# A change to a kernel

A Trainium2 kernel in raw Bass. Each change is traced through the code before it is run; then its result is given, and at the end why.

## The inputs

The reference program's inputs, by name, type and shape:

~~~text
x: float32 [32, 128, 128]
ctx_2048: float32 [32, 128, 256]
itok_Bx1_68_817: int32 [32, 1]
g_xattn: float32 [1]
g_ffn: float32 [1]
L0_xattn_b: float32 [128]
L0_ffn_wi: float32 [512, 128]
L0_ffn_bi: float32 [512]
L0_ffn_wo: float32 [128, 512]
L0_ffn_bo: float32 [128]
L0_ffn_lora_A: float32 [8, 16, 128]
L0_ffn_lora_B: float32 [8, 512, 16]
L0_ffn_gate_w: float32 [8, 128]
L0_ffn_gate_b: float32 [8]
~~~

## The kernel

This version passes the check below. Parts that the changes do not touch are left out, as marked.

~~~python
from contextlib import ExitStack
import concourse.bass as bass
from concourse import mybir
ALU = mybir.AluOpType
ACT = mybir.ActivationFunctionType
AX = mybir.AxisListType
F32 = mybir.dt.float32
F32R = mybir.dt.float32r
BF16 = mybir.dt.bfloat16
I32 = mybir.dt.int32
MASK = -1.0e12
EPS = 1.0e-5
QPART = [0, 0, 1, 1, 0, 2]
KPART = [0, 1, 0, 1, 2, 0]
STEP = 8
BIAS_ROW = 6
MAX_ROW = 7
PARTS = 3
def flamingo(nc, x, ctx, seq_len, g_xattn, g_ffn, b, wi, bi, wo, bo, lora_a, lora_b, gate_w, gate_b, out):
    B, S, D = x.shape
    H = 16
    DH = D // H
    F = wi.shape[0]
    E, R, _ = lora_a.shape
    FC = F // 128
    PAIRS = B // 2
    QUADS = B // 4
    SLOTS = 4
    HP = H // 2
    ROWS = 2 * DH
    CH = 4
    G = 4
# ... lines 33 to 38 stand in the diff
            return es.enter_context(nc.sbuf_tensor(name, shape, dt))
        def psum(name, shape, dt):
            return es.enter_context(nc.psum_tensor(name, shape, dt))
        def sem(name):
            return es.enter_context(nc.semaphore(name))
        X = sb("X", [128, B, D], F32)
        KV = sb("KV", [128, B, 2 * D], F32)
        ident = sb("ident", [128, 128], F32)
        identb = sb("identb", [128, 128], BF16)
        onesb = sb("onesb", [ROWS, 512], BF16)
        zerosb = sb("zerosb", [ROWS, 512], BF16)
        half_neg = sb("half_neg", [128, B], F32)
        seq_row = sb("seq_row", [128, B], I32)
        qscale = sb("qscale", [128, B], F32)
        gates = sb("gates", [128, 2], F32)
        tanh_g = sb("tanh_g", [128, 2], F32)
        seq_col = sb("seq_col", [B, 1], I32)
        seq_colf = sb("seq_colf", [B, 1], F32)
        key_id = sb("key_id", [B, S], F32)
        b_rows = sb("b_rows", [B, S], F32)
        mask_rows = sb("mask_rows", [B, S], F32)
        bias_rows = sb("bias_rows", [B, S], F32)
# ... lines 61 to 67 stand in the diff
        veps = sb("veps", [128, B], F32)
        rstd = sb("rstd", [128, B], F32)
        qmul = sb("qmul", [128, B], F32)
        qadd = sb("qadd", [128, B], F32)
        xhat = sb("xhat", [128, 2, 2, D], F32)
        kperm = sb("kperm", [128, 2, 2, D], F32)
        full = sb("full", [128, 512], F32)
        rest = sb("rest", [128, 2, 512], F32)
        part = sb("part", [128, 2, 2 * PARTS, 512], BF16)
# ... lines 77 to 84 left out
        o_norm = sb("o_norm", [128, 2, CH, G, DH], F32)
        wi_in = sb("wi_in", [128, FC, D], F32)
        wo_in = sb("wo_in", [128, FC * 128], F32)
        b_in = sb("b_in", [128, FC, E, R], F32)
        a_in = sb("a_in", [128, D], F32)
        gw_in = sb("gw_in", [E, D], F32)
# ... lines 91 to 99 left out
        bo_rows = sb("bo_rows", [128, D], F32)
        shift = sb("shift", [128, D], F32)
        gb_rows = sb("gb_rows", [128, E], F32)
        first = sb("first", [128, E], F32)
# ... lines 104 to 121 left out
        stack = lent.enter_context(nc.sbuf_tensor("stack", [128, SLOTS, HP, 1024], BF16))
        lent.close()
        xhat2 = sb("xhat2", [128, GT, D], F32)
# ... lines 125 to 128 left out
        base = sb("base", [128, GT, D], F32)
        h1 = sb("h1", [128, FC, 512], F32)
        hsum = sb("hsum", [128, FC, 512], F32)
        res = sb("res", [128, 2, GT, D], F32)
        bank = [psum(f"bank{i}", [128, 512], F32) for i in range(7)]
        bank_max = psum("bank_max", [128, 1024], BF16)
        sc1 = bank[0:2]
        sc2 = bank[2:4]
        o_acc, qk_t, o_t = bank[4:7]
        bank_out = bank_max[:, :].bitcast(F32)
        s_x = [sem(f"s_x{i}") for i in range(QUADS + 1)]
        s_kv = [sem(f"s_kv{i}") for i in range(QUADS + 1)]
        s_seq = sem("s_seq")
        s_col = sem("s_col")
        s_b = sem("s_b")
        s_gates = sem("s_gates")
        s_w = sem("s_w")
        s_pool_const = sem("s_pool_const")
        s_dve_const = sem("s_dve_const")
        s_bias = sem("s_bias")
        s_place = sem("s_place")
        s_lineT = sem("s_lineT")
# ... lines 151 to 156 stand in the diff
        s_wTc = sem("s_wTc")
        s_shift = sem("s_shift")
        s_stat = sem("s_stat")
# ... lines 160 to 171 left out
        s_t2 = sem("s_t2")
        s_t3 = sem("s_t3")
        s_stack = [sem(f"s_stack{i}") for i in range(2 * SLOTS)]
# ... lines 175 to 211 left out
        LEAD = 3
        WEIGHTS_AT = PAIRS - LEAD
        BATCHES = [(0, 2), (2, 4), (4, 8), (8, 12)] + [(n, n + 4) for n in range(12, B, 4)]
        NNORM = 5
        NMS = 4
        NST2 = 10
# ... lines 218 to 224 stand in the diff
            BN_AT += [2 * lo + k + 1 for k in range(hi - lo)]
        BN_AT += [2 * n + 1 for n in range(12, B)]
        UNITS1 = (2, 0, 3, 1)
# ... lines 228 to 231 left out
        def pair_part(i, p):
            return part[:, (p // 2) % 2, i:i + PARTS + 1:PARTS, 256 * (p % 2):256 * (p % 2) + 256]
        def transposed(p):
            return (qk_t, bank[2], bank[3])[p] if p < LEAD else qk_t
        def batch_of(n):
# ... lines 237 to 242 stand in the diff
            at = (c * G + g) * 32
            return vpad[:, n % 2, at:at + 32]
        def v_column(c):
            return (DH + 1) * c if c < CH - 1 else 0
        def chunk_bank(i):
            return bank[2 + i % 3]
        def ug_bank(t):
            return bank[t // 2]
        def bank_cols(t):
            return t[:, :].rearrange("p (j k) -> p j k", j=G)
        block = es.enter_context(nc.Block())
        @block.sync
# ... lines 255 to 260 stand in the diff
            def load_x(k):
                lo, hi = BATCHES[k]
                sp.dma_start(X[:, lo:hi, :], x_t[:, lo:hi, :]).then_inc(s_x[k], 16)
            def rows(s, r, lo, hi):
                return stack[r:r + STEP * (ROWS - 1) + 1:STEP, s, :, lo:hi]
            def fixed_rows(s):
                ones = onesb[:, None, :].to_broadcast([ROWS, HP, 512])
                sp.dma_start(rows(s, BIAS_ROW, 0, 512), ones).then_inc(s_fixed[s], 16)
                sp.dma_start(rows(s, MAX_ROW, 512, 1024), ones).then_inc(s_fixed[s], 16)
            def clear_max(Q):
                if Q >= SLOTS:
                    sp.wait_ge(s_sc2, 4 * CH * (Q - SLOTS + 1))
# ... lines 273 to 294 stand in the diff
                for c in range(FC):
                    sp.dma_start(b_in[:, c, :, :],
                                 lora_b[:, c * 128:(c + 1) * 128, :].rearrange("e p r -> p e r")).then_inc(s_w, 16)
                sp.dma_start(a_in[:, :], lora_a.rearrange("e r d -> (e r) d")).then_inc(s_w, 16)
                sp.dma_start(gw_in[:, :], gate_w).then_inc(s_w, 16)
                with nc.allow_non_contiguous_dma(reason="512 biases to columns, once"):
# ... lines 301 to 325 stand in the diff
                        load_kv(q // 2 + 4)
                    if q // 2 + 5 < len(BATCHES):
                        load_x(q // 2 + 5)
                if LEAD <= q + 3 < PAIRS:
                    if (q + 3) % 2 == 0:
                        clear_max((q + 3) // 2)
                        bias_to_stack((q + 3) // 2)
                    for i in range(PARTS):
                        pair_to_stack(q + 3, i)
                if q in (0, 2):
                    fixed_rows(2 + q // 2)
                if q == 9:
                    load_weights()
            for g in range(GROUPS):
                sp.wait_ge(s_fin, NFIN * (g + 1))
                sp.dma_start(out.rearrange("b s d -> s b d")[:, GT * g:GT * g + GT, :],
                             res[:, g % 2, :, :]).then_inc(s_out[g % 2], 16)
            sp.wait_ge(s_out[0], 16 * (GROUPS // 2))
            sp.wait_ge(s_out[1], 16 * (GROUPS // 2))
        @block.gpsimd
        def _(pool):
            pool.memset(half_neg[:, :], -0.5).then_inc(s_pow, 1)
            pool.memset(ident[:, :], 0.0).then_inc(s_pool_const, 1)
# ... lines 349 to 357 stand in the diff
                pool.wait_ge(s_place, 1)
                pool.affine_select(out=pattern[:, :].rearrange("p (i a m) -> p i a m", i=PARTS, a=2),
                                   in_=pattern[:, :].rearrange("p (i a m) -> p i a m", i=PARTS, a=2),
# ... lines 361 to 372 stand in the diff
                                   ALU.mult).then_inc(s_bias, 1)
                pool.wait_ge(s_bias, 2)
                pool.wait_ge(s_b, 16)
                pool.tensor_tensor(bias_rows[:, :], mask_rows[:, :], b_rows[:, :], ALU.add).then_inc(s_bias, 1)
            def bias_split():
                pool.wait_ge(s_bias, 3)
                pool.tensor_copy(bias_part[:, 0, :], bias_rows[:, :]).then_inc(s_bias, 1)
                pool.wait_ge(s_bias, 4)
                pool.tensor_tensor(bias_rest[:, :], bias_rows[:, :], bias_part[:, 0, :], ALU.subtract).then_inc(s_bias, 1)
                pool.wait_ge(s_bias, 5)
                pool.tensor_copy(bias_part[:, 1, :], bias_rest[:, :]).then_inc(s_bias, 1)
                pool.wait_ge(s_bias, 6)
                pool.tensor_tensor(bias_part[:, 2, :], bias_rest[:, :], bias_part[:, 1, :], ALU.subtract).then_inc(s_bias, 1)
            def ones_beside_v():
                pool.memset(vpad[:, :, :], 0.0).then_inc(s_pool_const, 1)
                pool.wait_ge(s_pool_const, POOL_CONSTS + 1)
                for s in range(2):
                    for c in range(CH):
                        for g in range(G):
                            at = (c * G + g) * 32 + v_column(c) + DH
                            last = pool.memset(vpad[:, s, at:at + 1], 1.0)
                        last.then_inc(s_vpad, 1)
            def power(k):
                lo, hi = BATCHES[k]
                pool.wait_ge(s_var, k + 1)
                pool.tensor_tensor(rstd[:, lo:hi], veps[:, lo:hi], half_neg[:, lo:hi], ALU.pow).then_inc(s_pow, 1)
            def permute_k(p):
                pool.wait_ge(s_kv[batch_of(2 * p)], 16)
                pool.wait_ge(s_qkT, p - 1)
                for i in range(2):
                    pool.tensor_copy(kperm[:, p % 2, i, :].rearrange("p (a d h) -> p a d h", a=2, d=DH),
                                     KV[:, 2 * p + i, 0:D].rearrange("p (a h d) -> p a d h", a=2, d=DH)
                                     ).then_inc(s_kperm, 1)
            def normalise(p):
                pool.wait_ge(s_add, batch_of(2 * p) - 1)
                pool.wait_ge(s_qkT, p - 1)
                for i in range(2):
                    pool.tensor_scalar(xhat[:, p % 2, i, :].rearrange("p (a d h) -> p a d h", a=2, d=DH),
                                       X[:, 2 * p + i, :].rearrange("p (a h d) -> p a d h", a=2, d=DH),
# ... lines 412 to 418 stand in the diff
                    pool.wait_ge(s_vpad, 2 * CH)
                v = KV[:, n, D:2 * D].rearrange("p (c g d) -> p c g d", c=CH, g=G)
                dst = vpad[:, n % 2, :].rearrange("p (c w) -> p c w", c=CH)[:, 0:CH - 1, 0:128]
                pool.tensor_copy(dst.rearrange("p c (g w) -> p c g w", g=G)[:, :, :, 0:DH],
                                 v[:, 0:CH - 1, :, :]).then_inc(s_vpad, 1)
                dst = vpad[:, n % 2, 128 * (CH - 1):128 * CH].rearrange("p (g w) -> p g w", g=G)
                pool.tensor_copy(dst[:, :, 0:DH], v[:, CH - 1, :, :]).then_inc(s_vpad, 1)
            def first_rest(p):
                pool.wait_ge(s_full, p - LEAD + 1)
                pool.wait_ge(s_t2, p)
                pool.wait_ge(s_t3, p)
                pool.tensor_tensor(halves(rest[:, p % 2, :]), halves(full[:, :]), pair_part(0, p),
                                   ALU.subtract).then_inc(s_rest, 1)
            def third_part(p):
                pool.wait_ge(s_t2, p + 1)
                pool.tensor_tensor(pair_part(2, p), halves(rest[:, p % 2, :]), pair_part(1, p),
                                   ALU.subtract).then_inc(s_t3, 1)
# ... lines 436 to 463 left out
            def make_base(g):
# ... lines 465 to 469 left out
                pool.tensor_tensor(base[:, :, :], gate[:, g % 2, :, None].to_broadcast([128, GT, D]),
                                   shift[:, None, :].to_broadcast([128, GT, D]), ALU.mult).then_inc(s_gated, 1)
                pool.wait_ge(s_gated, g + 1)
# ... lines 473 to 483 stand in the diff
            normalise(LEAD)
            pool.wait_ge(s_pool_const, 6)
            pool.affine_select(out=identb[:, :], in_=identb[:, :], compare_op=ALU.not_equal, fill=1.0, base=0,
                               pattern=[[-1, 128]], channel_multiplier=1).then_inc(s_pool_const, 1)
            power(3)
            ones_beside_v()
            pool.iota(first[:, :], pattern=[[-1, E]], base=E, channel_multiplier=0,
                      allow_small_or_imprecise_dtypes=True).then_inc(s_pool_const, 1)
# ... lines 492 to 497 stand in the diff
                    rsqrt2(0)
                if 0 <= 2 * q - 3 < B:
# ... lines 500 to 512 stand in the diff
                if q == WEIGHTS_AT + 1:
                    weight_low(wiT, wi_part, 2)
                if q == WEIGHTS_AT + 2:
                    weight_low(bT, b_part, 5)
                if q == PAIRS + 1:
                    rsqrt2(2)
                    x_low(0)
            for g in range(GROUPS):
                if g + 3 < GROUPS:
                    rsqrt2(g + 3)
                if g + 1 < GROUPS:
                    x_low(g + 1)
# ... lines 525 to 545 stand in the diff
                    act.wait_ge(s_qkT, p - 1)
                for i in range(2):
                    act.activation(kperm[:, p % 2, i, :].rearrange("p (a d h) -> p a d h", a=2, d=DH),
                                   KV[:, 2 * p + i, 0:D].rearrange("p (a h d) -> p a d h", a=2, d=DH),
                                   ACT.Copy).then_inc(s_kperm0, 1)
            def copy_weights(i):
                dst = (wiT, woT, bT)[i][:, :, :].rearrange("p c f -> p (c f)") if i < 3 else agT[:, :]
                act.wait_ge(s_wT, i + 1)
                act.activation(dst, qk_t[:, 0:dst.shape[1]], ACT.Copy).then_inc(s_wTc, 1)
                if i in (0, 2):
                    hi = (wi_part, None, b_part)[i][:, 0, :, :].rearrange("p c f -> p (c f)")
                    act.activation(hi, qk_t[:, :], ACT.Copy).then_inc(s_wTc, 1)
            def first_part(p):
                act.wait_ge(s_qkT, p + 1)
                if p >= 4:
                    act.wait_ge(s_stack[(p - 4) % len(s_stack)], stack_done(p - 4))
                act.activation(pair_part(0, p), halves(transposed(p)[:, :]), ACT.Copy).then_inc(s_t1, 1)
            def float_copy(p):
                act.wait_ge(s_rest, p)
                act.activation(full[:, :], qk_t[:, :], ACT.Copy).then_inc(s_full, 1)
            def second_part(p):
                act.wait_ge(s_rest, p + 1)
                act.activation(pair_part(1, p), halves(rest[:, p % 2, :]), ACT.Copy).then_inc(s_t2, 1)
# ... lines 569 to 574 left out
            def copy_o(n):
# ... lines 576 to 578 left out
                act.activation(o_rows[:, n % 2, :], o_acc[:, 0:256], ACT.Copy).then_inc(s_oc, 1)
            def copy_max(p):
                act.wait_ge(s_mT, p + 1)
                if p >= 2:
                    act.wait_ge(s_maxrow[(p - 2) % 4], 16 * ((p - 2) // 4 + 1))
                act.activation(max_rows[:, p % 2, :], bank_max[:, 0:256], ACT.Copy).then_inc(s_mTc, 1)
            def max_to_stack(p):
                act.wait_ge(s_mTc, p + 1)
                c0 = 256 * (p % 2)
                act.dma_start(stack[MAX_ROW:MAX_ROW + STEP * (ROWS - 1) + 1:STEP, (p // 2) % SLOTS, :, c0:c0 + 256],
                              max_rows[:, p % 2, :]).then_inc(s_maxrow[p % 4], 16)
# ... lines 590 to 597 left out
            def copy_xT(g):
# ... lines 599 to 602 left out
                act.activation(xT[:, g % 2, :], qk_t[:, :], ACT.Copy).then_inc(s_xTc, 1)
            def x_high(g):
# ... lines 605 to 607 left out
                act.activation(x_part[:, g % 2, 0, :], xT[:, g % 2, :], ACT.Copy).then_inc(s_x_hi, 1)
# ... lines 609 to 611 left out
            def copy_uT(g):
                for i, src in enumerate((qk_t, o_t)):
# ... lines 614 to 616 left out
                    act.activation(u_part[:, i, 0, :], src[:, :], ACT.Copy).then_inc(s_uTc, 1)
# ... lines 618 to 622 left out
                act.activation(h1[:, c, :], chunk_bank(i)[:, :], ACT.Relu,
                               bias=bi_col[:, c:c + 1]).then_inc(s_h1, 1)
            permute_k(0)
# ... lines 626 to 640 stand in the diff
                    for c in range(CH):
                        if 0 <= n < B:
                            exps(n, c)
# ... lines 644 to 660 stand in the diff
                        if at == (0, 0, 3):
                            normalise(0)
                        if at == (0, 1, 2):
# ... lines 664 to 692 left out
        def _(pe):
            pe.wait_ge(s_pool_const, 2)
            def transpose_weights(k):
                if k == 0:
                    pe.wait_ge(s_w, 16 * 11)
                    pe.wait_ge(s_full, PAIRS - LEAD)
                else:
                    pe.wait_ge(s_wTc, (2, 3, 5, 6)[k - 1])
                if k == 3:
                    pe.transpose(qk_t[:, 0:128], a_in[:, :], ident[:, :])
                    mm = pe.transpose(qk_t[:, 128:UW], gw_in[:, :], ident[0:E, 0:E])
                elif k == 4:
                    pe.wait_ge(s_shift, 2)
                    for c in range(FC):
                        mm = pe.matmul(qk_t[:, 0:D], bi_wide[:, c, :], woT[:, c, :], start=(c == 0), stop=(c == FC - 1))
                else:
                    for c in range(FC):
                        src = (wi_in[:, c, :], wo_in[:, c * 128:(c + 1) * 128],
                               b_in[:, c, :, :].rearrange("p e r -> p (e r)"))[k]
                        mm = pe.transpose(qk_t[:, c * 128:(c + 1) * 128], src, ident[:, :])
                mm.then_inc(s_wT, 1)
            def transpose_k(p):
                if p < LEAD:
                    pe.wait_ge(s_kperm0, 2 * (p + 1))
                else:
                    pe.wait_ge(s_kperm, 2 * (p - LEAD + 1))
                    pe.wait_ge(s_rest, LEAD)
                    if p > LEAD:
                        pe.wait_ge(s_full, p - LEAD)
                for i in range(2):
                    pe.transpose(transposed(p)[:, 256 + i * 128:256 + (i + 1) * 128], kperm[:, p % 2, i, :], ident[:, :])
            def transpose_q(p):
                if p < LEAD:
                    pe.wait_ge(s_xhat0, 2 * (p + 1))
                else:
                    pe.wait_ge(s_xhat, 2 * (p - LEAD + 1))
# ... lines 729 to 741 stand in the diff
                if first:
# ... lines 743 to 749 stand in the diff
                if second:
                    k, p = CH * n + c, n // 2
                    if c == 0 and n % 2 == 0:
                        pe.wait_ge(s_maxrow[p % 4], 16 * (p // 4 + 1))
                    if k == 0:
                        pe.wait_ge(s_rest, LEAD)
                    if k >= 2:
                        pe.wait_ge(s_exp, k - 1)
                for j in range(G):
                    if first:
                        (at, h0), q0 = score_rows(UNITS1[c]), (m % 4) * 128
                        mm = pe.matmul(sc1[i % 2][:, j * 128:(j + 1) * 128], stack[at, s, h0 + j, q0:q0 + 128],
                                       stack[at, s, h0 + j, 512 + q0:640 + q0], start=True, stop=True)
                        if j == G - 1:
                            mm.then_inc(s_sc1, 1)
                    if second:
                        (at, h0), q0, t = score_rows(UNITS2[c]), (n % 4) * 128, (n // 4) % SLOTS
                        mm = pe.matmul(sc2[k % 2][:, j * 128:(j + 1) * 128], stack[at, t, h0 + j, 512 + q0:640 + q0],
                                       stack[at, t, h0 + j, q0:q0 + 128], start=True, stop=True)
                        if j == G - 1:
                            mm.then_inc(s_sc2, 1)
            def transpose_max(p):
                pe.wait_ge(s_msplit, NMS * (p + 1))
                if p == 0:
                    pe.wait_ge(s_pool_const, POOL_CONSTS)
                else:
                    pe.wait_ge(s_mTc, p)
                for i in range(2):
                    mm = pe.transpose(bank_max[:, i * 128:(i + 1) * 128], max_part[:, p % 2, i, :], identb[:, :])
                mm.then_inc(s_mT, 1)
            def weigh_v(n, c):
                i = CH * n + c
                if c == 0:
                    pe.wait_ge(s_vpad, 2 * CH + 2 * (n + 1))
# ... lines 784 to 790 stand in the diff
                    mm = pe.matmul(o_acc[32 * j:32 * j + 32, c0:c0 + 128], v_window(n, UNITS2[c], j),
                                   probs[:, i % 4, j * 128:(j + 1) * 128], start=(c in (0, CH - 1)),
                                   stop=(c >= CH - 2))
                mm.then_inc(s_pv, 1)
            def transpose_o(n):
# ... lines 796 to 798 left out
                for i in range(2):
                    mm = pe.transpose(o_t[:, i * 128:(i + 1) * 128], o_rows[:, n % 2, i * 128:(i + 1) * 128], ident[:, :])
                mm.then_inc(s_oT, 1)
            def transpose_x(g):
# ... lines 803 to 809 left out
                for t in range(GT):
                    mm = pe.transpose(qk_t[:, t * 128:(t + 1) * 128], xhat2[:, t, :], ident[:, :])
                mm.then_inc(s_xT, 1)
            def lora_and_gates(g):
# ... lines 814 to 818 left out
                for t in range(GT):
                    c0 = (t % 2) * UW
                    mm = pe.matmul(ug_bank(t)[:, c0:c0 + UW], xT[:, g % 2, t * 128:(t + 1) * 128], agT[:, :],
                                   start=True, stop=True)
                mm.then_inc(s_ug, 1)
            def transpose_u(g):
                for i, dst in enumerate((qk_t, o_t)):
# ... lines 826 to 832 left out
                    for t in range(GT):
                        mm = pe.transpose(dst[:, t * 128:(t + 1) * 128],
                                          u[:, i, t, :, :].rearrange("p e r -> p (e r)"), ident[:, :])
                    mm.then_inc(s_uT, 1)
            def three(dst, w, v, start, stop, closed=False):
                for k, (a, b) in enumerate(((0, 0), (0, 1), (1, 0))):
                    mm = pe.matmul(dst, w[a], v[b], start=(start and k == 0), stop=(closed or (stop and k == 2)),
                                   skip_group_check=closed)
                return mm
# ... lines 842 to 860 left out
            def out_weights(g):
# ... lines 862 to 864 left out
                for t in range(GT):
                    for c in range(FC):
                        mm = pe.matmul(bank_out[:, t * 128:(t + 1) * 128], hsum[:, c, t * 128:(t + 1) * 128], woT[:, c, :],
                                       start=(c == 0), stop=(c == FC - 1))
                mm.then_inc(s_o, 1)
            def behind(j):
                if 0 <= j < CH * B:
                    weigh_v(j // CH, j % CH)
# ... lines 873 to 880 stand in the diff
                    for c in range(CH):
                        if c == 3:
                            behind(CH * n)
                        scores(m, n, c)
                        if i == 0:
                            if c == 0 and LEAD <= q + 3 < PAIRS:
                                transpose_k(q + 3)
                            if c == 2 and LEAD <= q + 3 < PAIRS:
                                transpose_q(q + 3)
                        if c == 3 and 0 <= n - 1 < B:
# ... lines 891 to 897 stand in the diff
                        at = (q - PAIRS, i, c)
                        if at == (0, 1, 1):
# ... lines 900 to 924 left out
        def _(dve):
            def stats_of(n):
                dve.wait_ge(s_x[batch_of(n)], 16)
# ... lines 928 to 931 left out
            def variances(k):
                lo, hi = BATCHES[k]
                dve.wait_ge(s_stat, 2 * hi)
                dve.tensor_scalar(veps[:, lo:hi], mv[:, lo:hi, 1], EPS, None, ALU.add).then_inc(s_var, 1)
            def scale(k):
                lo, hi = BATCHES[k]
# ... lines 938 to 940 left out
                dve.tensor_tensor(qmul[:, lo:hi], rstd[:, lo:hi], qscale[:, lo:hi], ALU.mult).then_inc(s_scale, 1)
                if k >= 2:
                    dve.wait_ge(s_scale, k + 1)
                    dve.scalar_tensor_tensor(out=qadd[:, lo:hi], in0=mv[:, lo:hi, 0], scalar=-1.0, in1=qmul[:, lo:hi],
                                             op0=ALU.mult, op1=ALU.mult).then_inc(s_add, 1)
            def moments_of(k):
                lo, hi = BATCHES[k]
                for n in range(lo, hi):
                    stats_of(n)
                for n in range(lo, hi):
                    aggregate(n)
                variances(k)
            def normalise(p):
# ... lines 954 to 956 left out
                for i in range(2):
                    n = 2 * p + i
                    dve.tensor_scalar(xhat[:, p % 2, i, :].rearrange("p (a d h) -> p a d h", a=2, d=DH),
                                      X[:, n, :].rearrange("p (a h d) -> p a d h", a=2, d=DH),
                                      mv[:, n, 0:1], qmul[:, n:n + 1], ALU.subtract, ALU.mult).then_inc(s_xhat0, 1)
            def first_rest(p):
                dve.wait_ge(s_t1, p + 1)
                if p >= 2:
                    dve.wait_ge(s_t2, p - 1)
                    dve.wait_ge(s_t3, p - 1)
                dve.tensor_tensor(halves(rest[:, p % 2, :]), halves(transposed(p)[:, :]), pair_part(0, p),
                                  ALU.subtract).then_inc(s_rest, 1)
            def third_part(p):
# ... lines 970 to 978 stand in the diff
            scale(0)
            normalise(0)
            moments_of(1)
            first_rest(0)
            scale(1)
            normalise(1)
            third_part(0)
            first_rest(1)
            moments_of(2)
            third_part(1)
            scale(2)
            normalise(2)
            moments_of(3)
# ... lines 992 to 997 stand in the diff
                if n % 2 == 0 and c == 0 and p >= 2:
                    dve.wait_ge(s_msplit, NMS * (p - 2) + 2)
# ... lines 1000 to 1002 left out
            def add_attention(n, step):
# ... lines 1004 to 1010 left out
                if step == 0:
                    dve.wait_ge(s_oT, n + 1)
                    dve.reciprocal(rs[:, 0:C3, :], sums[:, :, :, DH]).then_inc(s_norm, 1)
                elif step == 1:
                    dve.reciprocal(rs[:, C3, :], z[:, :, DH]).then_inc(s_norm, 1)
                elif step == 2:
                    dve.wait_ge(s_norm, o + 2)
                    dve.tensor_tensor(on[:, 0:C3, :, :], sums[:, :, :, 0:DH],
                                      rs[:, 0:C3, :, None].to_broadcast([128, C3, G, DH]), ALU.mult).then_inc(s_norm, 1)
                    dve.tensor_tensor(on[:, C3, :, :], z[:, :, 0:DH],
                                      rs[:, C3, :, None].to_broadcast([128, G, DH]), ALU.mult).then_inc(s_norm, 1)
                else:
                    if n == 0:
                        dve.wait_ge(s_tanh, 1)
                    dve.wait_ge(s_norm, o + 4)
                    dve.scalar_tensor_tensor(out=X[:, n, :], in0=on.rearrange("p c g d -> p (c g d)"),
                                             scalar=tanh_g[:, 0:1], in1=X[:, n, :], op0=ALU.mult,
# ... lines 1028 to 1051 left out
            def gates_shift(g):
                dve.wait_ge(s_ug, g + 1)
                if g == 0:
                    dve.wait_ge(s_pool_const, POOL_CONSTS + 2)
# ... lines 1056 to 1093 left out
            def gates_end(g):
# ... lines 1095 to 1099 left out
                gate_step(dve.tensor_scalar(gate[:, g % 2, :], lsum[:, :], tanh_g[:, 1:2], None, ALU.mult))
            def mask_u(g):
# ... lines 1102 to 1104 left out
                for k, m in enumerate((hot[:, 0, :, :], hot_diff[:, :, :])):
                    for i in range(2):
                        for_tiles = ug_bank(2 * i)[:, 0:2 * UW].rearrange("p (t w) -> p t w", t=2)[:, :, 0:E * R]
                        dve.tensor_tensor(u[:, k, 2 * i:2 * i + 2, :, :],
                                          for_tiles.rearrange("p t (e r) -> p t e r", e=E),
                                          m[:, 2 * i:2 * i + 2, :, None].to_broadcast([128, 2, E, R]),
# ... lines 1111 to 1130 left out
            for q in range(PAIRS + 3):
                for i in range(2):
                    m, n = 2 * q + i, 2 * (q - 2) + i
                    for c in range(CH):
# ... lines 1135 to 1137 left out
                        if c < 3 and 0 <= o < B:
                            if c == 0:
                                add_attention(o, 0)
                                add_attention(o, 1)
# ... lines 1142 to 1148 stand in the diff
                                variances(later // 4 + 1)
                        if (i, c) == (0, 0) and q % 2 == 0 and q >= 2 and q // 2 + 3 < len(BATCHES):
                            scale(q // 2 + 3)
                        at = (q - PAIRS, i, c)
# ... lines 1153 to 1178 left out
                        if (q, i, c) == (WEIGHTS_AT, 0, 3):
                            dve.wait_ge(s_w, 16 * 11)
                            dve.tensor_scalar(nbi_col[:, :], bi_col[:, :], -1.0, None, ALU.mult).then_inc(s_shift, 1)
                            dve.tensor_copy(bi_wide[:, :, :],
                                            bi_col[:, :, None].to_broadcast([128, FC, 128])).then_inc(s_shift, 1)
                        if (q, i, c) == (WEIGHTS_AT + 2, 1, 0):
                            dve.wait_ge(s_wT, 5)
                            dve.scalar_tensor_tensor(out=shift[:, :], in0=bo_rows[:, :], scalar=2.0, in1=qk_t[:, 0:D],
# ... lines 1187 to 1240 left out
~~~

## The check

Each version is built for the chip and then run in the instruction-level simulator with its race detector on. The run must end, and the outputs must be finite and agree with the reference within bounds. A version can fail by a data race, a semaphore race, a deadlock, NaN or inf, wrong values, a read of memory that it has not written, or a refusal by the build. The simulator fills memory that was never written with NaN and refuses most reads of bytes that still belong to an earlier tile. The race detector takes semaphore waits and drains, with what follows from them, as order. Queue order serves between TensorE's matmuls and transposes, except in the row-tile case below; on another engine it does not order a compute instruction's write after an earlier compute instruction's read, whatever the distance. It also counts as data races, when nothing orders them, two engines on one PSUM bank and 32-partition quadrant, reads included; two matmuls from different row tiles of one tiling mode into one bank and quadrant; and two Pool instructions in which different Q7 cores both read or both write the same 16 partitions, the cores being counted from each operand's start partition. A wait on an engine's compute instruction covers its earlier compute instructions. Most reads of SBUF or PSUM bytes last written under another tensor's name are refused, padding included.

## Change 1, to the kernel above

~~~diff
--- before.py
+++ after.py
@@ -33,6 +33,7 @@
     GT = 4
     GROUPS = B // GT
     UW = E * R + E
+    LINES = 2
     es = ExitStack()
     with es:
         def sb(name, shape, dt):
@@ -61,7 +62,7 @@
         bias_rest = sb("bias_rest", [B, S], F32)
         bias_part = sb("bias_part", [B, PARTS, S], BF16)
         bias_line = sb("bias_line", [ROWS, B * S], BF16)
-        place = sb("place", [B, 4, PARTS * ROWS], BF16)
+        place = sb("place", [B, 4 * LINES, PARTS * ROWS], BF16)
         pattern = sb("pattern", [B, PARTS * ROWS], BF16)
         stats = sb("stats", [128, B, 6], F32)
         mv = sb("mv", [128, B, 2], F32)
@@ -151,6 +152,8 @@
         s_line = sem("s_line")
         s_lines = sem("s_lines")
         s_blank = sem("s_blank")
+        s_ones = sem("s_ones")
+        s_v = [sem("s_v0"), sem("s_v1")]
         s_fixed = [sem(f"s_fixed{i}") for i in range(SLOTS)]
         s_tanh = sem("s_tanh")
         s_wT = sem("s_wT")
@@ -218,7 +221,8 @@
         NGATE = 21
         NFIN = GT
         POOL_CONSTS = 7
-        ZEROS = 5
+        ZEROS = 3
+        ONES_LINE = 5
         ONES = 1.0 + 16256 / 8388608
         BN_AT = []
         for lo, hi in BATCHES[:4]:
@@ -237,6 +241,15 @@
             return [n < hi for lo, hi in BATCHES].index(True)
         def stack_done(p):
             return 16 * (len(QPART) + (2 if p % 2 == 0 else 0)) * (p // (2 * SLOTS) + 1)
+        def slot_words(s):
+            return stack[:, s, :, :].rearrange("p h c -> p (h c)").bitcast(F32)
+        def residues(i):
+            return [r for r in range(len(QPART)) if max(QPART[r], KPART[r]) == i]
+        def products(p, r):
+            s, t, c0 = (p // 2) % SLOTS, (p // 2) % 2, 256 * (p % 2)
+            dst = stack[r:r + STEP * (ROWS - 1) + 1:STEP, s, :, :].rearrange("p h (s c) -> p h s c", s=2)
+            first, step = QPART[r], PARTS + KPART[r] - QPART[r]
+            return dst[:, :, :, c0:c0 + 256], part[:, t, first:first + step + 1:step, c0:c0 + 256]
         def halves(t):
             return t.rearrange("p (s c) -> p s c", s=2)
         def v_window(n, c, g):
@@ -255,6 +268,11 @@
         def _(sp):
             ctx_t = ctx.rearrange("b s d -> s b d")
             x_t = x.rearrange("b s d -> s b d")
+            def load_k(k):
+                lo, hi = BATCHES[k]
+                sp.dma_start(KV[:, lo:hi, 0:D], ctx_t[:, lo:hi, 0:D]).then_inc(s_kv[k], 16)
+            def load_v(lo, hi):
+                sp.dma_start(KV[:, lo:hi, D:2 * D], ctx_t[:, lo:hi, D:2 * D]).then_inc(s_v[0 if lo == 0 else 1], 16)
             def load_kv(k):
                 lo, hi = BATCHES[k]
                 sp.dma_start(KV[:, lo:hi, :], ctx_t[:, lo:hi, :]).then_inc(s_kv[k], 16)
@@ -273,22 +291,17 @@
                 sp.dma_start(rows(Q % SLOTS, MAX_ROW, 0, 512),
                              zerosb[:, None, :].to_broadcast([ROWS, HP, 512])).then_inc(s_stack[2 * Q % len(s_stack)], 16)
             def bias_to_stack(Q):
-                if Q == 0:
-                    sp.wait_ge(s_line, 1)
-                if Q == 1:
+                if Q < LINES:
+                    sp.wait_ge(s_line, Q + 1)
+                if Q == LINES:
                     sp.wait_ge(s_lines, 16 * 2 * PARTS)
                 sp.dma_start(rows(Q % SLOTS, BIAS_ROW, 512, 1024),
                              bias_line[:, None, 512 * Q:512 * Q + 512].to_broadcast([ROWS, HP, 512])
                              ).then_inc(s_stack[2 * Q % len(s_stack)], 16)
             def pair_to_stack(p, i):
-                s, t, c0 = (p // 2) % SLOTS, (p // 2) % 2, 256 * (p % 2)
                 sp.wait_ge((s_t1, s_t2, s_t3)[i], p + 1)
-                for r in range(len(QPART)):
-                    if max(QPART[r], KPART[r]) == i:
-                        dst = stack[r:r + STEP * (ROWS - 1) + 1:STEP, s, :, :].rearrange("p h (s c) -> p h s c", s=2)
-                        first, step = QPART[r], PARTS + KPART[r] - QPART[r]
-                        sp.dma_start(dst[:, :, :, c0:c0 + 256], part[:, t, first:first + step + 1:step, c0:c0 + 256]
-                                     ).then_inc(s_stack[p % len(s_stack)], 16)
+                for r in residues(i)[0:1 if i == 1 and p < LEAD else None]:
+                    sp.dma_start(*products(p, r)).then_inc(s_stack[p % len(s_stack)], 16)
             def load_weights():
                 sp.dma_start(wi_in[:, :, :], wi.rearrange("(c p) d -> p c d", p=128)).then_inc(s_w, 16)
                 sp.dma_start(wo_in[:, :], wo).then_inc(s_w, 16)
@@ -301,25 +314,31 @@
                     sp.dma_start(bi_col[:, :], bi.rearrange("(c p) -> p c", p=128)).then_inc(s_w, 16)
                 sp.dma_start(bo_rows[:, :], bo.rearrange("(o k) -> o k", o=1).to_broadcast([128, D])).then_inc(s_w, 16)
                 sp.dma_start(gb_rows[:, :], gate_b.rearrange("(o k) -> o k", o=1).to_broadcast([128, E])).then_inc(s_w, 16)
-            for k in range(3):
-                load_x(k)
-                load_kv(k)
+            load_x(0)
+            load_k(0)
+            load_x(1)
+            load_k(1)
+            sp.wait_ge(s_pool_const, ZEROS)
+            sp.wait_ge(s_ones, 2)
+            clear_max(0)
+            load_x(2)
+            load_k(2)
             load_x(3)
-            sp.wait_ge(s_pool_const, ZEROS)
-            fixed_rows(0)
-            clear_max(0)
             for i in range(PARTS):
                 pair_to_stack(0, i)
             bias_to_stack(0)
-            load_kv(3)
+            sp.wait_ge(s_pool_const, ONES_LINE)
+            fixed_rows(1)
+            load_k(3)
             for i in range(PARTS):
                 pair_to_stack(1, i)
-            fixed_rows(1)
             clear_max(1)
             bias_to_stack(1)
-            load_x(4)
             for i in range(PARTS):
                 pair_to_stack(2, i)
+            load_v(0, 4)
+            load_x(4)
+            load_v(4, 12)
             for q in range(PAIRS):
                 if q % 2 == 0:
                     if q // 2 + 4 < len(BATCHES):
@@ -349,9 +368,10 @@
             pool.wait_ge(s_pool_const, 1)
             pool.affine_select(out=ident[:, :], in_=ident[:, :], compare_op=ALU.not_equal, fill=1.0, base=0,
                                pattern=[[-1, 128]], channel_multiplier=1).then_inc(s_pool_const, 1)
+            pool.memset(zerosb[:, :].bitcast(F32), 0.0).then_inc(s_pool_const, 1)
+            pool.memset(slot_words(0)[:, 2048:4096], ONES).then_inc(s_ones, 1)
             pool.iota(key_id[:, :], pattern=[[1, S]], base=0, channel_multiplier=0,
                       allow_small_or_imprecise_dtypes=True).then_inc(s_pool_const, 1)
-            pool.memset(zerosb[:, :].bitcast(F32), 0.0).then_inc(s_pool_const, 1)
             pool.memset(onesb[:, :].bitcast(F32), ONES).then_inc(s_pool_const, 1)
             def bias_places():
                 pool.memset(pattern[:, :], 0.0).then_inc(s_place, 1)
@@ -361,12 +381,12 @@
                                    compare_op=ALU.not_equal, fill=1.0, base=0, pattern=[[1, PARTS], [0, 2], [-1, DH]],
                                    channel_multiplier=0).then_inc(s_place, 1)
                 pool.wait_ge(s_place, 2)
-                pool.affine_select(out=place[:, :, :], in_=pattern[:, None, :].to_broadcast([B, 4, PARTS * ROWS]),
+                pool.affine_select(out=place[:, :, :], in_=pattern[:, None, :].to_broadcast([B, 4 * LINES, PARTS * ROWS]),
                                    compare_op=ALU.is_equal, fill=0.0, base=0,
-                                   pattern=[[-1, 4], [0, PARTS * ROWS]], channel_multiplier=1).then_inc(s_place, 1)
+                                   pattern=[[-1, 4 * LINES], [0, PARTS * ROWS]], channel_multiplier=1).then_inc(s_place, 1)
             def bias_sum():
                 pool.wait_ge(s_col, 16)
-                pool.wait_ge(s_pool_const, 3)
+                pool.wait_ge(s_pool_const, 4)
                 pool.tensor_copy(seq_colf[:, :], seq_col[:, :]).then_inc(s_bias, 1)
                 pool.wait_ge(s_bias, 1)
                 pool.tensor_scalar(mask_rows[:, :], key_id[:, :], seq_colf[:, 0:1], MASK, ALU.is_ge,
@@ -412,7 +432,10 @@
                                        qmul[:, 2 * p + i:2 * p + i + 1], qadd[:, 2 * p + i:2 * p + i + 1],
                                        ALU.mult, ALU.add).then_inc(s_xhat, 1)
             def place_v(n):
-                pool.wait_ge(s_kv[batch_of(n)], 16)
+                if n < 12:
+                    pool.wait_ge(s_v[0 if n < 4 else 1], 16)
+                else:
+                    pool.wait_ge(s_kv[batch_of(n)], 16)
                 if n >= 2:
                     pool.wait_ge(s_pv, CH * (n - 1))
                 else:
@@ -473,11 +496,11 @@
                 pool.tensor_tensor(base[:, :, :], base[:, :, :], X[:, GT * g:GT * (g + 1), :],
                                    ALU.add).then_inc(s_base, 1)
             bias_places()
+            bias_sum()
             pool.wait_ge(s_pow, 1)
             power(0)
-            bias_sum()
+            bias_split()
             power(1)
-            bias_split()
             power(2)
             pool.memset(identb[:, :], 0.0).then_inc(s_pool_const, 1)
             permute_k(LEAD)
@@ -492,6 +515,9 @@
             for q in range(PAIRS + 3):
                 if 0 <= q - 1 < PAIRS:
                     split_max(q - 1)
+                if q == 0:
+                    first_rest(q + 3)
+                    third_part(q + 3)
                 if q + 4 < PAIRS:
                     permute_k(q + 4)
                 if q == PAIRS:
@@ -500,13 +526,13 @@
                     place_v(2 * q - 3)
                 if q + 4 < PAIRS:
                     normalise(q + 4)
-                if LEAD <= q + 3 < PAIRS:
+                if LEAD < q + 3 < PAIRS:
                     first_rest(q + 3)
                 if 0 <= 2 * q - 2 < B:
                     place_v(2 * q - 2)
                 if q == PAIRS:
                     rsqrt2(1)
-                if LEAD <= q + 3 < PAIRS:
+                if LEAD < q + 3 < PAIRS:
                     third_part(q + 3)
                 if q % 2 == 1 and q // 2 + 4 < len(BATCHES):
                     power(q // 2 + 4)
@@ -525,21 +551,26 @@
                 make_base(g)
         @block.scalar
         def _(act):
-            act.dma_start(seq_row[:, :], seq_len.rearrange("b o -> o b").to_broadcast([128, B])).then_inc(s_seq, 16)
             act.dma_start(seq_col[:, :], seq_len).then_inc(s_col, 16)
             act.dma_start(b_rows[:, :], b.rearrange("(o k) -> o k", o=1).to_broadcast([B, S])).then_inc(s_b, 16)
-            act.dma_start(gates[:, 0:1], g_xattn.rearrange("(o k) -> o k", o=1).to_broadcast([128, 1])).then_inc(s_gates, 16)
-            act.dma_start(gates[:, 1:2], g_ffn.rearrange("(o k) -> o k", o=1).to_broadcast([128, 1])).then_inc(s_gates, 16)
-            def copy_line():
-                act.wait_ge(s_lineT, 1)
-                act.activation(bias_line[:, 0:512], bank[4][0:ROWS, :], ACT.Copy).then_inc(s_line, 1)
+            act.dma_start(seq_row[:, :], seq_len.rearrange("b o -> o b").to_broadcast([128, B])).then_inc(s_seq, 16)
+            def load_gates():
+                act.dma_start(gates[:, 0:1], g_xattn.rearrange("(o k) -> o k", o=1).to_broadcast([128, 1])).then_inc(s_gates, 16)
+                act.dma_start(gates[:, 1:2], g_ffn.rearrange("(o k) -> o k", o=1).to_broadcast([128, 1])).then_inc(s_gates, 16)
+            def share_of_copies(p):
+                act.wait_ge(s_t2, p + 1)
+                for r in residues(1)[1:]:
+                    act.dma_start(*products(p, r)).then_inc(s_stack[p % len(s_stack)], 16)
+            def copy_line(Q):
+                act.wait_ge(s_lineT, Q + 1)
+                act.activation(bias_line[:, 512 * Q:512 * Q + 512], bank[4 + 2 * Q][0:ROWS, :], ACT.Copy).then_inc(s_line, 1)
             def later_lines():
                 act.wait_ge(s_bias, 7)
                 act.wait_ge(s_blank, 1)
                 for a in range(2):
                     for i in range(PARTS):
-                        act.dma_start(bias_line[DH * a + i:DH * a + i + 1, 512:].rearrange("p (b k) -> p b k", b=B - 4),
-                                      bias_part[4:, i, :]).then_inc(s_lines, 16)
+                        act.dma_start(bias_line[DH * a + i:DH * a + i + 1, 512 * LINES:].rearrange("p (b k) -> p b k", k=S),
+                                      bias_part[4 * LINES:, i, :]).then_inc(s_lines, 16)
             def permute_k(p):
                 act.wait_ge(s_kv[p], 16)
                 if p >= 2:
@@ -626,15 +657,17 @@
             first_part(0)
             permute_k(1)
             second_part(0)
+            share_of_copies(0)
+            copy_line(0)
             first_part(1)
+            permute_k(2)
             second_part(1)
-            copy_line()
-            later_lines()
-            permute_k(2)
+            share_of_copies(1)
+            copy_line(1)
             first_part(2)
+            load_gates()
             second_part(2)
-            act.wait_ge(s_gates, 32)
-            act.activation(tanh_g[:, :], gates[:, :], ACT.Tanh).then_inc(s_tanh, 1)
+            share_of_copies(2)
             for q in range(PAIRS + 3):
                 for i in range(2):
                     n = 2 * (q - 2) + i
@@ -644,17 +677,21 @@
                         if c == 1 and 0 <= n - 1 < B:
                             copy_o(n - 1)
                         if i == 0:
-                            if c == 2 and 0 <= q - 1 < PAIRS:
-                                copy_max(q - 1)
                             if c == 2 and LEAD <= q + 3 < PAIRS:
                                 first_part(q + 3)
                             if c == 3 and 0 <= q - 1 < PAIRS:
-                                max_to_stack(q - 1)
+                                copy_max(q - 1)
                             if c == 3 and LEAD <= q + 3 < PAIRS:
                                 float_copy(q + 3)
+                            if c == 3 and 0 <= q - 1 < PAIRS:
+                                max_to_stack(q - 1)
                         else:
                             if c == 2 and LEAD <= q + 3 < PAIRS:
                                 second_part(q + 3)
+                        if (q, i, c) == (0, 1, 3):
+                            later_lines()
+                            act.wait_ge(s_gates, 32)
+                            act.activation(tanh_g[:, :], gates[:, :], ACT.Tanh).then_inc(s_tanh, 1)
                         if c == 3 and 0 <= 2 * (q - WEIGHTS_AT) + i < 4:
                             copy_weights(2 * (q - WEIGHTS_AT) + i)
                         at = (q - PAIRS, i, c)
@@ -729,13 +766,15 @@
                 for i in range(2):
                     mm = pe.transpose(transposed(p)[:, i * 128:(i + 1) * 128], xhat[:, p % 2, i, :], ident[:, :])
                 mm.then_inc(s_qkT, 1)
-            def place_bias():
-                pe.wait_ge(s_bias, 7)
-                pe.wait_ge(s_place, 3)
+            def place_bias(Q):
+                if Q == 0:
+                    pe.wait_ge(s_bias, 7)
+                    pe.wait_ge(s_place, 3)
                 for j in range(4):
                     for i in range(PARTS):
-                        mm = pe.matmul(bank[4][0:ROWS, j * 128:(j + 1) * 128], place[:, j, i * ROWS:(i + 1) * ROWS],
-                                       bias_part[:, i, :], start=(i == 0), stop=(i == PARTS - 1))
+                        mm = pe.matmul(bank[4 + 2 * Q][0:ROWS, j * 128:(j + 1) * 128],
+                                       place[:, 4 * Q + j, i * ROWS:(i + 1) * ROWS], bias_part[:, i, :],
+                                       start=(i == 0), stop=(i == PARTS - 1))
                 mm.then_inc(s_lineT, 1)
             def scores(m, n, c):
                 first, second = 0 <= m < B, 0 <= n < B
@@ -743,7 +782,7 @@
                     i, p, s = CH * m + c, m // 2, (m // 4) % SLOTS
                     if c == 0 and m % 2 == 0:
                         pe.wait_ge(s_stack[p % len(s_stack)], stack_done(p))
-                        if p < 2 * SLOTS and p % 2 == 0:
+                        if 2 <= p < 2 * SLOTS and p % 2 == 0:
                             pe.wait_ge(s_fixed[s], 32)
                     if i >= 2:
                         pe.wait_ge(s_max, i - 1)
@@ -784,7 +823,7 @@
                     if n >= 1:
                         pe.wait_ge(s_oc, n)
                     else:
-                        pe.wait_ge(s_line, 1)
+                        pe.wait_ge(s_line, LINES)
                 pe.wait_ge(s_exp, i + 1)
                 c0 = 128 if c == CH - 1 else 0
                 for j in range(G):
@@ -873,8 +912,8 @@
             for p in range(LEAD):
                 transpose_k(p)
                 transpose_q(p)
-                if p == 1:
-                    place_bias()
+                if p < LINES:
+                    place_bias(p)
             for q in range(PAIRS + 3):
                 for i in range(2):
                     m, n = 2 * q + i, 2 * (q - 2) + i
@@ -891,7 +930,7 @@
                             transpose_o(n - 1)
                         if c != 2:
                             behind(CH * n + c - 2)
-                        if i == 0 and c == 1 and 0 <= q - 1 < PAIRS:
+                        if i == 0 and c == 2 and 0 <= q - 1 < PAIRS:
                             transpose_max(q - 1)
                         if c == 2 and 0 <= 2 * (q - WEIGHTS_AT) + i < 5:
                             transpose_weights(2 * (q - WEIGHTS_AT) + i)
@@ -970,9 +1009,9 @@
                 dve.wait_ge(s_t2, p + 1)
                 dve.tensor_tensor(pair_part(2, p), halves(rest[:, p % 2, :]), pair_part(1, p),
                                   ALU.subtract).then_inc(s_t3, 1)
-            dve.memset(bias_line[:, 512:].bitcast(F32), 0.0).then_inc(s_blank, 1)
+            dve.memset(slot_words(0)[:, 0:2048], ONES).then_inc(s_ones, 1)
+            moments_of(0)
             dve.memset(max_part[:, :, :, :], 0.0).then_inc(s_dve_const, 1)
-            moments_of(0)
             dve.wait_ge(s_seq, 16)
             dve.tensor_scalar(qscale[:, :], seq_row[:, :], 0.0, float(DH) ** -0.5, ALU.is_gt,
                               ALU.mult).then_inc(s_dve_const, 1)
@@ -992,6 +1031,7 @@
             first_rest(2)
             third_part(2)
             scale(3)
+            dve.memset(bias_line[:, 512 * LINES:].bitcast(F32), 0.0).then_inc(s_blank, 1)
             def row_max(n, c):
                 i, p = CH * n + c, n // 2
                 dve.wait_ge(s_sc1, i + 1)
@@ -1142,7 +1182,9 @@
                             else:
                                 add_attention(o, c + 1)
                         later = 12 + 2 * q + (i if q % 2 == 0 else c - 1)
-                        if later < B and (c == 2 if q % 2 == 0 else i == 0 and c in (1, 2)):
+                        if q == 1:
+                            later = 12 + c
+                        if q >= 1 and later < B and (c == 2 if q % 2 == 0 else i == 0 and (q == 1 or c in (1, 2))):
                             stats_of(later)
                             aggregate(later)
                             if later % 4 == 3:
~~~

### Trace

1. Hunks in order.
- LINES=2 is new. `place` grows to [B, 8, 48] bf16. Semaphores s_ones and s_v[2] are new. ZEROS becomes 3 and ONES_LINE is 5.
- Helpers slot_words, residues and products are added, and KV loads split into K and V.
- SP prologue is reordered. fixed_rows(0) is gone, and some part copies move to the ACT queue.
- Pool: zerosb comes before the iota, a slot 0 memset is added, bias work moves earlier, place_v waits on s_v, and pair 3's split moves forward.
- ACT: DMAs are reordered, copy_line takes Q (banks 4 and 6), later_lines and tanh move to (0,1,3), copy_max moves to c=3.
- PE: place_bias(Q), the s_fixed guard, s_line LINES in weigh_v, transpose_max at c=2.
- DVE: memset of slot 0's other half, bias_line blanking moved, statistics of 12..15 all in q=1.

2. Slot 0's constants. A slot has 8*1024 bf16 = 4096 fp32 words per partition. DVE fills 0:2048 and Pool 2048:4096, so they are disjoint and complete. ONES is 0x3F803F80, two bf16 ones. BIAS_ROW columns 0:512 and MAX_ROW columns 512:1024 thus hold what fixed_rows(0) wrote. The other rows are overwritten: rows r = 0..5 by products, BIAS 512:1024 by bias_to_stack, MAX 0:512 by clear_max.

3. Can a DMA land before a memset? SP runs `sp.wait_ge(s_ones, 2)` before clear_max(0). Exactly two increments exist, so 2 means both. ACT's copies lack that wait. share_of_copies(0) waits s_t2 1; second_part(0) waited s_rest 1 from DVE, whose slot memset is its first instruction. For Pool, first_rest(0) follows scale(0), which consumes rstd from power(0), issued after Pool's memset. The wait inside scale is left out, but rstd needs one, and s_pow is the semaphore power raises. Both halves are therefore ordered before ACT's DMA.

4. Does s_stack still add up? residues(0)=[0], residues(1)=[1,2,3], residues(2)=[4,5]. For p<3 SP issues 0, 1, 4, 5 and ACT issues 2, 3: six. Pair 0 adds clear_max and bias for 8*16=128, equal to stack_done(0). Pair 1 has 96 and pair 2 has 128. For p≥3 the slice end is None, so SP issues all six. Could increments of pair 8 meet pair 0's wait? They follow s_t1 9 and, for even pairs, s_sc2 16, both after it. ACT's residue 2 reads parts 1 and 3, residue 3 parts 1 and 4; all come from first_part and second_part, covered by s_t2 p+1.

5. Scores no longer wait s_fixed for p=0. PE's s_stack[0] ≥ 128 needs clear_max's DMA, issued after s_ones 2, so the ones are ordered. Slot 1 gets fixed_rows(1), slots 2 and 3 at q=0 and q=2; waits are at p=2, 4, 6. None is left waiting on slot 0.

6. Pool constants: ident 1, select 2, zerosb 3, key_id 4, onesb 5, identb 6, 7, vpad 8, first 9. The waits ZEROS=3, key_id 4, ONES_LINE 5, identb 6, POOL_CONSTS+1 = 8 and POOL_CONSTS+2 = 9 all match. DVE's max_part and qscale keep their relative s_dve_const order.

7. Bias lines. place[:, 4Q+j] keeps the pattern only on partition 4Q+j, so Q=1 gives batches 4..7 in columns 512..1023. The Q=0 waits on s_bias 7 and s_place 3 cover Q=1. Column groups run to completion one after another, so a later start clearing the bank's bits harms none, as the Trainium skill's PSUM page describes. Line 1 goes to bank 6 (o_t), not qk_t. Next writers there are weigh_v (bank 4) and transpose_o (bank 6), both behind PE's `pe.wait_ge(s_line, LINES)`. copy_line reads 16 rows of each bank after s_lineT Q+1. The rest covers B-8 batches on both DMA sides.

8. Is the blanking safe? DVE clears from column 1024 after scale(3), and later_lines waits s_blank 1. copy_line writes only 0:1024. SP waits s_lines 96 at Q=2, first reached at q=1.

9. Prologue cycle? PE: pair 0, line 0, pair 1, line 1, pair 2. place_bias(0) needs Pool's bias_split, which follows power(0); power(0) needs s_var 1 from DVE and x batch 0 already issued. ACT copy_line(0) then opens, first_part(1), permute_k(2) needs s_kv[2] (issued before SP's first pair wait) and s_qkT 1. second_part(1) needs DVE first_rest(1), after normalise(1) on power(1). x batches 2 and 3 are issued before SP blocks. DVE normalise(2) follows third_part(1), released by second_part(1). copy_line(1) needs PE's line 1, which needs only pair 1. The chain advances.

10. q=0 on Pool: first_rest(3) needs s_full 1, from ACT float_copy(3) after first_part(3), needing PE transpose_q(3) at c=2. That needs kperm and xhat of pair 3, done before the loop, and DVE's row maxima, after scale(3) on power(3), also before the loop. third_part(3) needs ACT second_part(3) at (0,1,2), before later_lines. permute_k(4) comes after and is wanted only at q=1. s_rest changes producer: Pool's fourth follows s_full, which follows s_rest 3, so the counts are not mixed.

11. V loads. place_v(0..3) waits s_v0 and 4..11 s_v1; ranges (0,4) and (4,12) match, with one 16-increment each. n≥12 uses load_kv. K permutes read only 0:D under s_kv. load_v sits after pair_to_stack(2), and the first place_v is at q=1; nothing the prologue needs depends on it.

12. transpose_max at c=2. At q=1, PE issues transpose_q(4) first, so ACT first_part(4) passes, then waits s_msplit 4. Pool's split_max(0) is first in q=1, after third_part(3). ACT copy_max(0) at c=3 follows, then float_copy(4), then max_to_stack(0). The row is needed by second scores at q=2. At q=PAIRS max_to_stack still precedes the ACT events at (0,0,3). The inner waits of split_max are left out.

13. Statistics: at q=1, c=0..3 gives 12..15, i=0 only; at 15 variances(4) runs. q=2 gives 16, 17; q=3 gives 18, 19. Order is unchanged, so BN_AT=2n+1 holds. load_x(4) precedes. power(4) ends Pool's q=1, waits s_var 5, and DVE scale(4) comes at q=2. No cycle, as second_part(4) does not need scale(4).

14. Legality and space. ACT starts DMAs of the shape SP used, both HWDGE. Memsets are fp32 views of SBUF. `place` adds 384 bytes per partition; the total cannot be formed from the printed lines. tanh waits s_gates 32, and its first user waits s_tanh.

15. Weighing. No fault was met. The riskiest new access is ACT's direct copy into slot 0 without an s_ones wait; `act.wait_ge(s_t2, p + 1)` closes it through DVE's s_rest and Pool's power(0). Remaining doubt lies in omitted waits and in space. The forecast is a pass.

Verdict before the run: it passes the check (chance of passing: 86 in 100).

### Result

The version passed the check. It also gave the right result on a Trainium2 chip.

## Why change 1 passed

A near version failed with a semaphore race:

~~~text
SemaphoreRace: Pool (I-399) waits for semaphore $132 s_v >= 16, which can be met by SP (I-92) (incremented it to 16) and also by SP (I-94) (incremented it to 32): on hardware the wait may pass after either.
~~~

From that version to this one:

~~~diff
--- before.py
+++ after.py
@@ -154,5 +154,5 @@
         s_blank = sem("s_blank")
         s_ones = sem("s_ones")
-        s_v = sem("s_v")
+        s_v = [sem("s_v0"), sem("s_v1")]
         s_fixed = [sem(f"s_fixed{i}") for i in range(SLOTS)]
         s_tanh = sem("s_tanh")
@@ -273,5 +273,5 @@
                 sp.dma_start(KV[:, lo:hi, 0:D], ctx_t[:, lo:hi, 0:D]).then_inc(s_kv[k], 16)
             def load_v(lo, hi):
-                sp.dma_start(KV[:, lo:hi, D:2 * D], ctx_t[:, lo:hi, D:2 * D]).then_inc(s_v, 16)
+                sp.dma_start(KV[:, lo:hi, D:2 * D], ctx_t[:, lo:hi, D:2 * D]).then_inc(s_v[0 if lo == 0 else 1], 16)
             def load_kv(k):
                 lo, hi = BATCHES[k]
@@ -434,5 +434,5 @@
             def place_v(n):
                 if n < 12:
-                    pool.wait_ge(s_v, 16 if n < 4 else 32)
+                    pool.wait_ge(s_v[0 if n < 4 else 1], 16)
                 else:
                     pool.wait_ge(s_kv[batch_of(n)], 16)
~~~

The place that broke in the near version was the V loads. SP issues `load_v(0, 4)`, then `load_x(4)`, then `load_v(4, 12)`, with no wait between the two V loads. Pool must know which one has landed.

In the near version both loads raised `s_v` by 16, and `pool.wait_ge(s_v, 16 if n < 4 else 32)` guarded the reads. The message says that Pool's wait for `s_v >= 16` can be met by SP (I-92), which took it to 16, and also by SP (I-94), which took it to 32. These are the two V loads, since only `load_v` raises `s_v`.

The rule is in the message and in the Trainium skill's DMA page: DMAs in flight together may finish in either order, and a shared count can fill with parts of both. The count then does not show that the V columns of batches 0 to 3 are in SBUF.

Here `s_v[0 if lo == 0 else 1]` gives each load its own semaphore. Each receives one increment of 16, and `pool.wait_ge(s_v[0 if n < 4 else 1], 16)` selects by the same split: batches 0 to 3, and 4 to 11. From batch 12 on, the full loads still raise `s_kv[k]`, one semaphore per batch range. K reads keep `s_kv` and touch only columns `0:D`.

The trace in hindsight. The forecast was right. Step 11 decided it: it matched the ranges (0,4) and (4,12) to `s_v0` and `s_v1`, "with one 16-increment each", which is what the near version lacked. It did not say that one shared counter would race, and step 15 ranked ACT's copy into slot 0 as riskier. That copy is ordered as well. Step 9's "x batches 2 and 3 are issued before SP blocks" holds only for SP's pair waits: `sp.wait_ge(s_pool_const, ZEROS)` and `sp.wait_ge(s_ones, 2)` stand before `load_x(2)`, and early memsets on Pool and DVE meet them. Steps 3 and 12 rested partly on left-out lines, the waits inside `scale` and `split_max`; step 14 could not form the space total. The pass settles those doubts for the build and the simulator, and the chip run gave the right result.

To carry over. When one load is split into several DMAs that are in flight together, check that each part a consumer waits for separately has its own semaphore, and that the wait picks it by the same index ranges as the load.
